# Dummy matmuls on the tensor engine around the input setup, the two layer-norm transposes and the degree counts

A Trainium2 kernel in raw Bass, reviewed for correctness before it was run.

## The reference

~~~python
import numpy as np
import jax
import jax.numpy as jnp
def _softmax(x, axis=-1):
    return jax.nn.softmax(x, axis=axis)
def _gelu(x):
    return jax.nn.gelu(x, approximate=True)
def _silu(x):
    return jax.nn.silu(x)
def _sigmoid(x):
    return jax.nn.sigmoid(x)
def _layernorm(x, axis=-1, eps=1e-05):
    m = jnp.mean(x, axis=axis, keepdims=True)
    v = jnp.var(x, axis=axis, keepdims=True)
    return (x - m) / jnp.sqrt(v + eps)
def _scatter_add(tgt, idx, src, axis=0):
    return tgt.at[idx].add(src)
def _segment_sum(src, seg, n):
    return jax.ops.segment_sum(src, seg, n)
kernel_name = 'mk_gnn_preln_d2_gnn_r32_1899d2'
def setup_inputs(seed: int=0):
    np.random.seed(seed)
    _w = jnp.asarray
    def _rec_inputs():
        import jax
        import jax.numpy as jnp
        _gk = jax.random.key(seed)
        x = -0.000202 + 1 * jax.random.normal(jax.random.fold_in(_gk, 1), (3125, 64), jnp.float32)
        _s = jax.random.randint(jax.random.fold_in(_gk, 2), (50000,), 0, 3125, jnp.int32)
        _d = jax.random.randint(jax.random.fold_in(_gk, 3), (50000,), 0, 3125, jnp.int32)
        _loop = jnp.arange(3125, dtype=jnp.int32)
        src = jnp.concatenate([_s, _d, _loop])
        dst = jnp.concatenate([_d, _s, _loop])
        _o = jnp.argsort(dst, stable=True)
        src = src[_o]
        dst = dst[_o]
        edge_weight = jax.random.uniform(jax.random.fold_in(_gk, 12), (103125,), jnp.float32, 0.0, 0.0625)
        return (x, src, dst, edge_weight)
    x, src, dst, edge_weight = _rec_inputs()
    def _L0_gnn_setup():
        import jax, jax.numpy as jnp
        import numpy as np
        N_NODES = 3125
        N_EDGES = 50000
        F_IN = 64
        F_HID = 64
        CURV = 1.0
        MIN_NORM = 1e-15
        PROJ_EPS = 0.004
        def _artanh(x):
            x = jnp.clip(x, -1.0 + 1e-07, 1.0 - 1e-07)
            return 0.5 * (jnp.log1p(x) - jnp.log1p(-x))
        def _norm(x):
            return jnp.sqrt(jnp.clip(jnp.sum(x * x, axis=-1, keepdims=True), MIN_NORM))
        def proj(x, c):
            maxnorm = (1.0 - PROJ_EPS) / jnp.sqrt(c)
            n = _norm(x)
            return jnp.where(n > maxnorm, x / n * maxnorm, x)
        def expmap0(u, c):
            sc = jnp.sqrt(c)
            n = _norm(u)
            return jnp.tanh(sc * n) * u / (sc * n)
        def logmap0(p, c):
            sc = jnp.sqrt(c)
            n = _norm(p)
            return _artanh(sc * n) * p / (sc * n)
        def mobius_add(x, y, c):
            x2 = jnp.sum(x * x, -1, keepdims=True)
            y2 = jnp.sum(y * y, -1, keepdims=True)
            xy = jnp.sum(x * y, -1, keepdims=True)
            num = (1.0 + 2.0 * c * xy + c * y2) * x + (1.0 - c * x2) * y
            den = 1.0 + 2.0 * c * xy + c * c * x2 * y2
            return num / jnp.clip(den, MIN_NORM)
        def mobius_matvec(M, x, c):
            sc = jnp.sqrt(c)
            xn = _norm(x)
            mx = x @ M.T
            mxn = _norm(mx)
            res = jnp.tanh(mxn / xn * _artanh(sc * xn)) * mx / (mxn * sc)
            zero = jnp.all(mx == 0, axis=-1, keepdims=True)
            return jnp.where(zero, jnp.zeros_like(res), res)
        def hyp_linear(x, W, b, c):
            res = proj(mobius_matvec(W, x, c), c)
            hyp_b = proj(expmap0(b.reshape(1, -1), c), c)
            return proj(mobius_add(res, hyp_b, c), c)
        def hyp_agg(x, src, dst, w, c, n_nodes):
            xt = logmap0(x, c)
            msg = xt[src] * w[:, None]
            agg = jax.ops.segment_sum(msg, dst, num_segments=n_nodes)
            return proj(expmap0(agg, c), c)
        def hyp_act(x, c_in, c_out):
            xt = jax.nn.relu(logmap0(x, c_in))
            return proj(expmap0(xt, c_out), c_out)
        def hgnn_layer(x, W, b, src, dst, w, c_in, c_out, n_nodes):
            h = hyp_linear(x, W, b, c_in)
            h = hyp_agg(h, src, dst, w, c_in, n_nodes)
            return hyp_act(h, c_in, c_out)
        key = jax.random.key(seed)
        ks = jax.random.split(key, 7)
        x = jax.random.normal(ks[0], (N_NODES, F_IN), dtype=jnp.float32)
        edge_index = jax.random.randint(ks[1], (2, N_EDGES), 0, N_NODES, dtype=jnp.int64 if jax.config.jax_enable_x64 else jnp.int32)
        edge_weight = jax.random.uniform(ks[2], (N_EDGES,), dtype=jnp.float32) / 16.0
        W0 = jax.random.normal(ks[3], (F_HID, F_IN), dtype=jnp.float32) * 0.1
        b0 = jax.random.normal(ks[4], (F_HID,), dtype=jnp.float32) * 0.1
        W1 = jax.random.normal(ks[5], (F_HID, F_HID), dtype=jnp.float32) * 0.1
        b1 = jax.random.normal(ks[6], (F_HID,), dtype=jnp.float32) * 0.1
        return {'x': x, 'edge_index': edge_index, 'edge_weight': edge_weight, 'W0': W0, 'b0': b0, 'W1': W1, 'b1': b1}
    _L0_gnn_all = _L0_gnn_setup()
    _L0_gnn_in = {k: v for k, v in _L0_gnn_all.items() if k in ('W0', 'b0', 'W1', 'b1')}
    del _L0_gnn_all
    def _L1_gnn_setup():
        import jax, jax.numpy as jnp
        import numpy as np
        N_NODES = 50000
        N_EDGES = 25000
        D_FEAT = 64
        D_HID = 128
        D_OUT = 64
        key = jax.random.key(seed)
        k1, k2, k3, k4 = jax.random.split(key, 4)
        x = jax.random.normal(k1, (N_NODES, D_FEAT), dtype=jnp.float32)
        edge_index = jax.random.randint(k2, (2, N_EDGES), 0, N_NODES, dtype=jnp.int64)
        W1 = jax.random.normal(k3, (2 * D_FEAT, D_HID), dtype=jnp.float32) / np.sqrt(2 * D_FEAT)
        b1 = jnp.zeros((D_HID,), dtype=jnp.float32)
        W2 = jax.random.normal(k4, (D_HID, D_OUT), dtype=jnp.float32) / np.sqrt(D_HID)
        b2 = jnp.zeros((D_OUT,), dtype=jnp.float32)
        return {'x': x, 'edge_index': edge_index, 'W1': W1, 'b1': b1, 'W2': W2, 'b2': b2}
    _L1_gnn_all = _L1_gnn_setup()
    _L1_gnn_in = {k: v for k, v in _L1_gnn_all.items() if k in ('W1', 'b1', 'W2', 'b2')}
    del _L1_gnn_all
    return {'x': x, 'src': src, 'dst': dst, 'edge_weight': edge_weight, 'L0_gnn_W0': _L0_gnn_in['W0'], 'L0_gnn_b0': _L0_gnn_in['b0'], 'L0_gnn_W1': _L0_gnn_in['W1'], 'L0_gnn_b1': _L0_gnn_in['b1'], 'L1_gnn_W1': _L1_gnn_in['W1'], 'L1_gnn_b1': _L1_gnn_in['b1'], 'L1_gnn_W2': _L1_gnn_in['W2'], 'L1_gnn_b2': _L1_gnn_in['b2']}
def reference(x, src, dst, edge_weight, L0_gnn_W0, L0_gnn_b0, L0_gnn_W1, L0_gnn_b1, L1_gnn_W1, L1_gnn_b1, L1_gnn_W2, L1_gnn_b2):
    import jax
    import jax.numpy as jnp
    def _L0_gnn_ref(x, edge_index, edge_weight, W0, b0, W1, b1):
        import jax, jax.numpy as jnp
        import numpy as np
        N_NODES = 3125
        N_EDGES = 50000
        F_IN = 64
        F_HID = 64
        CURV = 1.0
        MIN_NORM = 1e-15
        PROJ_EPS = 0.004
        def _artanh(x):
            x = jnp.clip(x, -1.0 + 1e-07, 1.0 - 1e-07)
            return 0.5 * (jnp.log1p(x) - jnp.log1p(-x))
        def _norm(x):
            return jnp.sqrt(jnp.clip(jnp.sum(x * x, axis=-1, keepdims=True), MIN_NORM))
        def proj(x, c):
            maxnorm = (1.0 - PROJ_EPS) / jnp.sqrt(c)
            n = _norm(x)
            return jnp.where(n > maxnorm, x / n * maxnorm, x)
        def expmap0(u, c):
            sc = jnp.sqrt(c)
            n = _norm(u)
            return jnp.tanh(sc * n) * u / (sc * n)
        def logmap0(p, c):
            sc = jnp.sqrt(c)
            n = _norm(p)
            return _artanh(sc * n) * p / (sc * n)
        def mobius_add(x, y, c):
            x2 = jnp.sum(x * x, -1, keepdims=True)
            y2 = jnp.sum(y * y, -1, keepdims=True)
            xy = jnp.sum(x * y, -1, keepdims=True)
            num = (1.0 + 2.0 * c * xy + c * y2) * x + (1.0 - c * x2) * y
            den = 1.0 + 2.0 * c * xy + c * c * x2 * y2
            return num / jnp.clip(den, MIN_NORM)
        def mobius_matvec(M, x, c):
            sc = jnp.sqrt(c)
            xn = _norm(x)
            mx = x @ M.T
            mxn = _norm(mx)
            res = jnp.tanh(mxn / xn * _artanh(sc * xn)) * mx / (mxn * sc)
            zero = jnp.all(mx == 0, axis=-1, keepdims=True)
            return jnp.where(zero, jnp.zeros_like(res), res)
        def hyp_linear(x, W, b, c):
            res = proj(mobius_matvec(W, x, c), c)
            hyp_b = proj(expmap0(b.reshape(1, -1), c), c)
            return proj(mobius_add(res, hyp_b, c), c)
        def hyp_agg(x, src, dst, w, c, n_nodes):
            xt = logmap0(x, c)
            msg = xt[src] * w[:, None]
            agg = jax.ops.segment_sum(msg, dst, num_segments=n_nodes)
            return proj(expmap0(agg, c), c)
        def hyp_act(x, c_in, c_out):
            xt = jax.nn.relu(logmap0(x, c_in))
            return proj(expmap0(xt, c_out), c_out)
        def hgnn_layer(x, W, b, src, dst, w, c_in, c_out, n_nodes):
            h = hyp_linear(x, W, b, c_in)
            h = hyp_agg(h, src, dst, w, c_in, n_nodes)
            return hyp_act(h, c_in, c_out)
        src, dst = (edge_index[0], edge_index[1])
        h = proj(expmap0(x, CURV), CURV)
        h = hgnn_layer(h, W0, b0, src, dst, edge_weight, CURV, CURV, N_NODES)
        h = hgnn_layer(h, W1, b1, src, dst, edge_weight, CURV, CURV, N_NODES)
        return h
    def _L1_gnn_ref(x, edge_index, W1, b1, W2, b2):
        import jax, jax.numpy as jnp
        import numpy as np
        N_NODES = 50000
        N_EDGES = 25000
        D_FEAT = 64
        D_HID = 128
        D_OUT = 64
        n = x.shape[0]
        loops = jnp.arange(n, dtype=edge_index.dtype)
        src = jnp.concatenate([edge_index[0], loops])
        dst = jnp.concatenate([edge_index[1], loops])
        edge_features = jnp.concatenate([x[src], x[dst]], axis=-1)
        h = jax.nn.relu(edge_features @ W1 + b1)
        edge_out = h @ W2 + b2
        agg = jax.ops.segment_sum(edge_out, dst, num_segments=n)
        counts = jax.ops.segment_sum(jnp.ones_like(dst, dtype=edge_out.dtype), dst, num_segments=n)
        return agg / jnp.clip(counts, 1.0)[:, None]
    edge_index = jnp.stack([src, dst])
    h = jnp.maximum(_layernorm(x, axis=-1), 0.0)
    x = x + _L0_gnn_ref(h, edge_index, edge_weight, L0_gnn_W0, L0_gnn_b0, L0_gnn_W1, L0_gnn_b1)
    h = jnp.maximum(_layernorm(x, axis=-1), 0.0)
    x = x + _L1_gnn_ref(h, edge_index, L1_gnn_W1, L1_gnn_b1, L1_gnn_W2, L1_gnn_b2)
    return x
_drawn_inputs = setup_inputs
def setup_inputs(seed=0):
    import zlib
    import numpy as np
    out = dict(_drawn_inputs(seed))
    spreads = {'L1_gnn_b1': (0.0, 0.1), 'L1_gnn_b2': (0.0, 0.1)}
    factors = {}
    for name, (base, spread) in spreads.items():
        noise = np.random.default_rng([zlib.crc32(name.encode()), seed]).standard_normal(out[name].shape)
        drawn = base * np.exp(spread * noise) if base else spread * noise
        out[name] = jnp.asarray(drawn.astype(out[name].dtype))
    for name, factor in factors.items():
        out[name] = (out[name] * factor).astype(out[name].dtype)
    return out
~~~

## The kernel before

This version passed the check below.

Parts that the change does not touch are left out, as marked.

~~~python
import concourse.bass as bass
from concourse import mybir
from contextlib import ExitStack
N = 3125
F = 64
HID = 128
E = 103125
PN = 125
NB = N // PN
TE = 128
GT = 16
GE = GT * TE
NG = -(-E // GE)
PAIRS = (NG - 1) // 2
AHEAD = 2
TILES = (NG + AHEAD) * GT
LAST = -(-(E - (NG - 1) * GE) // TE)
NS = 128
FIELDS = 5
CB = 7
EB = 26
DB = EB // 2
ROUNDS = 12
assert NG == 4 * (ROUNDS + 1) - 1
CHUNKS = [range(b, min(b + CB, NB)) for b in range(0, NB, CB)]
W = 72
HW = W // 2
HR = 3 * HW
NV = -(-N // W)
NW = N + W
SECOND = 6
PRIMED = 2
QUADS = [range(b, min(b + 4, NB)) for b in range(0, NB, 4)]
MIN_NORM = 1e-15
MAXNORM = 1.0 - 0.004
CLIP = 1.0 - 1e-07
ARENA = 30928
ARTANH = [1.0 / k for k in (13, 11, 9, 7, 5, 3)]
SMALL = 0.3
def gnn_kernel(nc, x, src_t, dst_t, w_t, dst_row, w0T, b0, w1T, b1, W1, eb1, W2, eb2, out):
    f32, bf16, i32 = mybir.dt.float32, mybir.dt.bfloat16, mybir.dt.int32
    ALU = mybir.AluOpType
    ACT = mybir.ActivationFunctionType
    X = mybir.AxisListType.X
    ctx = ExitStack()
    with ctx:
        def sb(name, shape, dt=f32):
            return ctx.enter_context(nc.sbuf_tensor(name, shape, dt))
        def sem(name):
            return ctx.enter_context(nc.semaphore(name))
        xt_d = nc.dram_tensor("xt_table", (N, F), f32, kind="Internal").ap()
        p_d = nc.dram_tensor("p_table", (N, HID), f32, kind="Internal").ap()
        qf_d = nc.dram_tensor("q_full", (N, HID), f32, kind="Internal").ap()
        off_d = nc.dram_tensor("offset_rows", (NG, GE), bf16, kind="Internal").ap()
        slot_d = nc.dram_tensor("slot_rows", (NG + AHEAD, 2 * EB * NS), bf16, kind="Internal").ap()
        a_d = nc.dram_tensor("adjacency", (NG, 128, NB * W), f32, kind="Internal").ap()
        q_d = nc.dram_tensor("q_table", (NW, 3 * HID), bf16, kind="Internal").ap()
# ... lines 58 to 61 left out
        A = sb("A", [PN, NB, F])
# ... lines 63 to 65 left out
        B = Bw[0:PN, :].rearrange("p (b f) -> p b f", b=NB)
        C = Cw[0:PN, :].rearrange("p (b f) -> p b f", b=NB)
        HT = HTw[0:F + 1, 0:NB * PN].rearrange("f (b p) -> f b p", b=NB)
        aggTw = sb("aggTw", [128, NW])
        RT = sb("RT", [HID, NW])
# ... lines 71 to 78 left out
        ZQ = sb("ZQ", [W, 3 * HID], bf16)
# ... lines 80 to 83 left out
        ones = sb("ones", [128, 128])
        onesb = sb("onesb", [128, 128], bf16)
        before = sb("before", [128, 128], bf16)
        rampi = sb("rampi", [128, 128], i32)
        ramp = sb("ramp", [128, 128])
        rampb = sb("rampb", [128, 128], bf16)
        ramp1b = sb("ramp1b", [128, W], bf16)
        identb = sb("identb", [128, 128], bf16)
        colpi = sb("colpi", [128, 1], i32)
        colp = sb("colp", [128, 1])
# ... lines 94 to 116 left out
        BK = [carve(GT * DB, bf16).rearrange("p (t b) -> p t b", b=EB) for _ in range(2)]
        BP = carve(GT * EB).rearrange("p (t b) -> p t b", b=EB)
        S1 = [carve(GT * NS // 2, bf16).rearrange("p (s t) -> p s t", t=GT) for _ in range(2)]
        GF = [carve(GT * FIELDS * DB, bf16).rearrange("p (t f b) -> p t f b", f=FIELDS, b=EB)
              for _ in range(2)]
        OS = [carve(NB * 64, bf16).rearrange("p (b n) -> p b n", b=NB) for _ in range(2)]
        OD = carve(NB * HW, bf16).rearrange("p (b w) -> p b w", w=W)
        WD = [carve(3 * NB * HW, bf16).rearrange("p (c b w) -> p c b w", c=3, w=W) for _ in range(2)]
        AB = [carve(NB * W).rearrange("p (b w) -> p b w", w=W) for _ in range(2)]
        ABS = AB + [arena[:, i * NB * W:(i + 1) * NB * W].rearrange("p (b w) -> p b w", w=W)
                    for i in range(SECOND - 2)]
        offb = [carve(GT, bf16).rearrange("p (t d) -> p t d", d=2) for _ in range(2)]
        OC = [carve(GT * W // 2, bf16).rearrange("p (t w) -> p t w", w=W) for _ in range(2)]
# ... lines 130 to 134 left out
        PQ = carve(NB * HID)[0:PN].rearrange("p (b h) -> p b h", h=HID)
        P3 = carve(NB * 3 * HID // 2, bf16, PN).rearrange("p (b c h) -> p b c h", c=3, h=HID)
        GP = [carve(GT * HID).rearrange("p (t h) -> p t h", h=HID) for _ in range(2)]
        early = at[0]
        H = [carve(GT * HID).rearrange("p (t h) -> p t h", h=HID) for _ in range(2)]
        O = [carve(GT * W).rearrange("p (t w) -> p t w", w=W) for _ in range(2)]
        dbc = [carve(GE // 2, bf16, HR) for _ in range(2)]
        OT = [[carve(GE // 2, bf16, HR), aggTw[0:HR, 0:GE // 2].bitcast(bf16)],
# ... lines 143 to 157 left out
        RQ = carve(NB * HID, parts=PN).rearrange("p (b h) -> p b h", h=HID)
        at[0] = end - 2 * NB * W - NB * NS
        QF = carve(NB * HID, parts=PN).rearrange("p (b h) -> p b h", h=HID)
        row_i = arena[0:NG, 7 * TILES:7 * TILES + GE].bitcast(i32)
        row_b = arena[0:NG, 7 * TILES + GE:7 * TILES + 3 * GE // 2].bitcast(bf16)
        G = GP[0][:, 0:GT // 2, :].rearrange("p t (a f) -> p (t a) f", a=2)
        M = H[0].rearrange("p t h -> p (t h)")[:, 0:GT * (F + 1)].rearrange("p (t f) -> p t f", t=GT)
# ... lines 165 to 168 left out
        PS = ctx.enter_context(nc.psum_tensor("PS", [128, 4096], f32))
        MU = PS[0:PN, 0:NB * F].rearrange("p (b f) -> p b f", b=NB)
        def bank(n):
            return PS[:, 512 * n:512 * n + 512]
        prefix_ps = bank(0)[:, 0:GT * EB].rearrange("p (t b) -> p t b", b=EB)
        slots_ps = bank(1)[:, 0:FIELDS * EB].rearrange("p (f b) -> p f b", b=EB)
        agg_ps = bank(2)[:, 0:W]
        row_t_ps = bank(3)[0:2 * EB, 0:NS]
        agg2_ps = [bank(4 + k)[:, 0:W] for k in range(2)]
        cnt_ps = bank(3)[0:1, 0:W]
        blocks_ps = [bank(4 + c)[:, 0:len(bs) * W].rearrange("p (b w) -> p b w", w=W)
                     for c, bs in enumerate(CHUNKS)]
        any_ps = bank(6)[:, 0:W]
        r_ps, rs_ps = bank(6)[:, 0:W], bank(7)[:, 0:W]
        ts_ps = [bank(4 + i).rearrange("p (b h) -> p b h", h=HID) for i in range(2)]
        t_ps = [PS[:, 1024 * k:1024 * k + 1024].rearrange("p (t h) -> p t h", h=HID) for k in range(2)]
        fold_ps = [bank(c)[0:F, :] for c in range(7)]
        sums_ps = [PS[0:PN, o:o + NB * F].rearrange("p (b f) -> p b f", b=NB) for o in (2048, 2048 - F)]
        edges_in, x_in, weights_in = sem("edges_in"), sem("x_in"), sem("weights_in")
# ... lines 188 to 265 left out
        def rounds(eng, step):
            step(0, 0, True)
            step(0, 1, False)
            with eng.Fori(1, ROUNDS) as j:
# ... lines 270 to 403 left out
        def _(pool):
# ... lines 405 to 408 left out
            pool.iota(vtabi[:, :], [[W, NV]], base=0, channel_multiplier=0).then_inc(consts_set, 1)
            pool.memset(onesb[:, :], 1.0).then_inc(consts_set, 1)
            pool.memset(before[:, :], 1.0).then_inc(consts_set, 1)
            pool.memset(identb[:, :], 0.0).then_inc(consts_set, 1)
            pool.wait_ge(consts_set, 10)
            pool.affine_select(out=identb[:, :], in_=identb[:, :], compare_op=ALU.not_equal, fill=1.0,
                               base=0, pattern=[[-1, 128]], channel_multiplier=1).then_inc(consts_set, 1)
            pool.affine_select(out=ident[:, :], in_=ident[:, :], compare_op=ALU.not_equal, fill=1.0,
# ... lines 417 to 466 left out
        Y_FUNCS = [ACT.Sqrt, ACT.Tanh, ACT.Sqrt]
        EXP_FUNCS = [ACT.Sqrt, ACT.Tanh, ACT.Sqrt]
        LINEAR_FUNCS = [ACT.Sqrt, ACT.Ln, ACT.Sqrt, ACT.Tanh, ACT.Sqrt]
        LOG_FUNCS = [ACT.Sqrt, ACT.Sqrt, ACT.Ln]
# ... lines 471 to 596 left out
        def _(ve):
# ... lines 598 to 613 left out
            P_ = slice(0, PN)
# ... lines 615 to 886 left out
                    ve.wait_ge(added2, 2 * g + PRIMED)
                    win = aggTw[:, bass.ds(base, W)]
                    nc.vector.tensor_tensor(win, win, agg2_ps[k], ALU.add).then_inc(added2, 1)
                    ve.wait_ge(counted, nth(g))
                    win = degree[:, bass.ds(base, W)]
                    nc.vector.tensor_tensor(win, win, cnt_ps, ALU.add).then_inc(added2, 1)
                second_groups(ve, body)
                ve.wait_ge(added2, 2 * NG + PRIMED)
            def any_order(i):
                dest = RT if i == 2 else aggTw[0:F, :]
                source = any_ps if i == 2 else any_ps[0:F, :]
                if i < 2:
                    if i == 0:
                        ve.wait_ge(agg_cleared, 1)
                    else:
                        ve.wait_ge(folded_ps, 1)
                    ve.memset(aggTw[:, :], 0.0).then_inc(any_cleared, 1)
                    ve.memset(degree, 0.0).then_inc(any_cleared, 1)
                    ve.memset(M[:, :, F:F + 1], 1.0).then_inc(any_cleared, 1)
                    ve.wait_ge(any_cleared, 3 * (i + 1))
                with ve.Fori(0, NG) as g:
                    cols = bass.ds(g * GT, GT)
                    if i == 2:
                        ve.wait_ge(any_rows[i], nth(g - 1))
                        nc.vector.tensor_scalar(idx[1][:, :], dstT[:, cols], 0.0, None, ALU.max)\
                            .then_inc(any_qidx[i], 1)
                        ve.wait_ge(any_gathered_q[i], 16 * GT * (g + 1))
                    ve.wait_ge(any_gathered[i], 16 * GT * (g + 1))
                    ve.wait_ge(any_sum[i], NV * g + PRIMED)
                    if i == 2:
                        nc.vector.tensor_tensor(GP[0], GP[0], GP[1], ALU.add).then_inc(any_dloc[i], 1)
                        ve.wait_ge(any_dloc[i], (NV + 1) * g + 1 + PRIMED)
                        nc.vector.tensor_scalar(H[0], GP[0], 0.0, None, ALU.max).then_inc(any_rows[i], 1)
                    else:
                        nc.vector.tensor_tensor(M[:, :, 0:F], G, wT[:, cols].unsqueeze(2)
                                                .broadcast_to([128, GT, F]), ALU.mult).then_inc(any_rows[i], 1)
                    with ve.Fori(0, NV) as v:
                        n = g * NV + v
                        ve.wait_ge(any_onehot[i], nth(n - 1))
                        nc.vector.tensor_scalar(dloc[0][:, :], dstT[:, cols], vtab[:, bass.ds(v, 1)], None,
                                                ALU.subtract).then_inc(any_dloc[i], 1)
                        ve.wait_ge(any_dloc[i], nth(n + (g + 1 if i == 2 else 0)))
                        ve.wait_ge(any_sum[i], nth(n - 1))
                        for t in range(GT):
                            last = nc.vector.tensor_scalar(O[0][:, t, :], ramp[:, 0:W], dloc[0][:, t:t + 1],
                                                           None, ALU.is_equal)
                        last.then_inc(any_onehot[i], 1)
                        ve.wait_ge(any_sum[i], nth(n))
                        ve.wait_ge(any_added[i], nth(n - 1))
                        if i < 2:
                            win = degree[:, bass.ds(v * W, W)]
                            nc.vector.tensor_tensor(win, win, any_ps[F:F + 1, :], ALU.add)
                        win = dest[:, bass.ds(v * W, W)]
                        nc.vector.tensor_tensor(win, win, source, ALU.add).then_inc(any_added[i], 1)
                ve.wait_ge(any_added[i], nth(NG * NV - 1))
            def check_ranks():
                link(ve.tensor_reduce(flag[:, 2:3], rankT, X, ALU.max))
                ve.tensor_scalar(flag[:, 3:4], flag[:, 2:3], float(NS - 1), None, ALU.is_le).then_inc(ranks_set, 1)
                ve.wait_ge(ranks_ps, 1)
                link(ve.tensor_scalar(flag[:, 4:5], PS[:, 3072:3073], 128.0, None, ALU.is_equal))
                link(ve.tensor_scalar(flag[:, 4:5], flag[:, 4:5], flag[:, 1:2], None, ALU.mult))
                ve.tensor_copy(oki[0:1, 1:2], flag[0:1, 4:5]).then_inc(ranks_checked, 1)
            def act_scales(l):
                ve.sem_inc(sums_set, 1)
                ve.wait_ge(rows_ps, l + 1)
                ask_square()
                squares_ready()
                link(ve.tensor_reduce(row(Q_), B[:, :, :], X, ALU.add))
                link(ve.scalar_tensor_tensor(C[:, :, :], sums_ps[l], 0.0, B[:, :, :], ALU.is_gt, ALU.mult))
                link(ve.tensor_reduce(row(SS), C[:, :, :], X, ALU.add))
                expmap(row(S), row(Q_))
                project(row(S), row(Q_))
                tt(row(T2), row(S), row(S), ALU.mult)
                tt(row(T2), row(T2), row(Q_), ALU.mult)
                norm(row(NX), row(T2))
                artanh_ratio(row(ATN), row(NX))
                tt(row(ATN), row(S), row(ATN), ALU.mult)
                tt(row(T3), row(ATN), row(ATN), ALU.mult)
                tt(row(Q_), row(T3), row(SS), ALU.mult)
                expmap(row(S), row(Q_))
                project(row(S), row(Q_))
                tt(row(S), row(S), row(ATN), ALU.mult)
            for l in range(2):
                linear(l)
                if l == 0:
                    fast = in_order(ve, 0)
                    with ve.If(fast == 1):
                        ve.wait_ge(xt_set, 1)
                        ve.wait_ge(agg_cleared, 1)
                        first_layer()
                    check_ranks()
                    fast = in_order(ve, 1)
                else:
                    with ve.If(fast == 1):
                        ve.wait_ge(xt_set, 2)
                        ve.wait_ge(agg_cleared, 3)
                        second_layer()
                with ve.If(fast == 0):
                    any_order(l)
                act_scales(l)
            link(ve.scalar_tensor_tensor(A[:, :, :], sums_ps[1], 0.0, wide(row(S)), ALU.max, ALU.mult))
            tt(x_sb[:, :, :], x_sb[:, :, :], A[:, :, :], ALU.add)
            layer_norm(A[:, :, :], x_sb[:, :, :])
            ve.sem_inc(norm_in, 1)
            ve.wait_ge(counts_ps, 1)
            link(ve.tensor_copy(row(Z), PS[0:PN, 3584:3584 + NB]))
            ts(row(Z), row(Z), 1.0, ALU.add, 1.0, ALU.max)
            link(ve.reciprocal(row(Z), row(Z)))
            tt(x_sb[:, :, :], x_sb[:, :, :], b2b[P_, :].unsqueeze(1).broadcast_to([PN, NB, F]), ALU.add)
            link(ve.memset(RT[:, N:NW], 0.0))
            ve.wait_ge(p_stored, 16)
            for c in range(2):
                ve.wait_ge(parts_set, 2 * c + 1)
                ve.tensor_tensor(PQ, PQ, P3[:, :, c, :], ALU.subtract).then_inc(rest_set, 1)
                ve.wait_ge(parts_set, 2 * c + 2)
                ve.tensor_tensor(RQ, RQ if c else QF, Q3[:, :, c, :], ALU.subtract).then_inc(rest_set, 1)
            ve.wait_ge(self_set, 1)
            def destinations(j, c):
                i, k, g = step_of(j, c), c, f_group(j, c)
                ve.wait_ge(onehot_set, nth(i - 2))
                nc.vector.tensor_copy(dloc[k][:, :], offT[:, bass.ds(g * GT, GT)]).then_inc(dloc_set, 1)
                ve.wait_ge(dloc_set, nth(i))
                ve.wait_ge(sum_done, nth(i - 2))
                nc.vector.tensor_tensor(O[k], ramp[:, 0:W].unsqueeze(1).broadcast_to([128, GT, W]),
                                        dloc[k][:, :].unsqueeze(2).broadcast_to([128, GT, W]),
                                        ALU.is_equal).then_inc(onehot_set, 1)
                ve.wait_ge(dst_in[k], 8 * (i - k) + 16)
                ve.wait_ge(t_done, nth(2 * (i - 2) + 1))
                for a in range(2):
                    last = nc.vector.tensor_scalar(OT[k][a], dbc[k], halfp[0:HR, a:a + 1], None, ALU.is_equal)
                last.then_inc(onehotT_set, 1)
            def slot_rows(j, c):
                m, k, g = step_of(j, c), c, s_group(j, c)
                ve.wait_ge(slots_in, 80 * (m + 1))
                ve.wait_ge(s_sum_done, nth(m - 2))
                nc.vector.tensor_scalar(OTs[k].rearrange("p b s -> p (b s)"), src_bc, colp[0:PN, :], None,
                                        ALU.is_equal)
                for a in range(2):
                    nc.vector.tensor_scalar(OTd[k][a].rearrange("p b s -> p (b s)"), dst_bc,
                                            halfp[0:HR, 2 + a:3 + a], None, ALU.is_equal)
                nc.vector.tensor_tensor(Os[k], ramp[:, 1:1 + W].unsqueeze(1).broadcast_to([128, NB, W]),
                                        slot_dst[:, bass.ds(g, 1), :].rearrange("p g b -> p (g b)")
                                        .unsqueeze(2).broadcast_to([128, NB, W]),
                                        ALU.is_equal).then_inc(s_onehots_set, 1)
            def add_q(j, c):
                i, k = step_of(j, c), c
                tiles = LAST if is_last(j, c) else GT
                ve.wait_ge(gathered[k], 8 * GT * (i - k) + 16 * tiles)
                for half in range(2):
                    ve.wait_ge(t_done, nth(2 * i + half))
                    part = GP[k][:, 8 * half:8 * half + 8, :]
                    nc.vector.tensor_tensor(part, part, t_ps[half], ALU.add).then_inc(t_added, 1)
            def add_messages(g, q, ps):
                base = window(ve, g)
                ve.wait_ge(rt_added, nth(q - 1))
                win = RT[:, bass.ds(base, W)]
                nc.vector.tensor_tensor(win, win, ps, ALU.add).then_inc(rt_added, 1)
            def add_gathered(j, c):
                ve.wait_ge(sum_done, nth(step_of(j, c)))
                add_messages(f_group(j, c), f_added(j, c), r_ps)
            def add_slots(j, c):
                ve.wait_ge(s_sum_done, nth(step_of(j, c)))
                add_messages(s_group(j, c), s_added(j, c), rs_ps)
            def add_step(j, c, first):
                if not first:
                    add_slots(*back(j, c))
                if not is_last(j, c):
                    if not is_last(*ahead(j, c)):
                        slot_rows(*ahead(j, c))
                    destinations(*ahead(j, c))
                if not first:
                    add_gathered(*back(j, c))
                add_q(j, c)
            with ve.If(fast == 1):
                slot_rows(0, 0)
                destinations(0, 0)
                rounds(ve, add_step)
                add_gathered(ROUNDS, 1)
                ve.wait_ge(rt_added, nth(f_added(ROUNDS, 1)))
            with ve.If(fast == 0):
                any_order(2)
            ve.sem_inc(fin_ps, 1)
            ve.wait_ge(fin_ps, 2)
            tt(A[:, :, :], MU, wide(row(Z)), ALU.mult)
            ve.tensor_tensor(A[:, :, :], A[:, :, :], x_sb[:, :, :], ALU.add).then_inc(fin_set, 1)
        @block.tensor
        def _(pe):
            mm = nc.tensor.matmul
            pe.wait_ge(primed, 1)
            def transposes():
                for b in range(NB):
                    last = nc.tensor.transpose(PS[0:F, 512 * (b // 4) + PN * (b % 4):
                                                  512 * (b // 4) + PN * (b % 4) + PN],
                                               A[:, b, :], ident[0:PN, 0:PN])
                return last
            def product(weights):
                for b in range(NB):
                    last = mm(MU[:, b, :], HT[0:F, b, :], weights, start=True, stop=True)
                return last
            pe.wait_ge(edges_in, 48)
            pe.wait_ge(consts_set, 13)
            pe.wait_ge(vec, 1)
            mm(PS[:, 3584:3584 + NG + AHEAD], ones[0:1, :], dstT[0:1, :].rearrange("p (g t) -> p g t", t=GT)[:, :, 0],
               start=True, stop=True).then_inc(base_ps, 1)
            pe.wait_ge(norm_in, 1)
            mm(PS[:, 3072:3073], ones[:, :], flag[:, 0:1], start=True, stop=True).then_inc(base_ps, 1)
            pe.wait_ge(norm_in, 2)
            pe.wait_ge(table_set, 1)
            transposes().then_inc(ht_ps, 1)
            pe.wait_ge(ht_set, 1)
            pe.wait_ge(weights_in, 16 * 9)
            product(w0_sb[:, :]).then_inc(mu_ps, 1)
            def prefix(g, k):
                pe.wait_ge(bucket_set, nth(g))
                pe.wait_ge(picked, nth(g - 1))
                mm(prefix_ps, before[:, :], BK[k], start=True, stop=False)
                for d in range(1, GT):
                    last = mm(prefix_ps[:, d:GT, :], onesb[:, :], BK[k][:, 0:GT - d, :], start=False,
                              stop=(d == GT - 1))
                last.then_inc(prefix_done, 1)
            def fill_slots(g, k):
                pe.wait_ge(slot1_set, nth(g))
                pe.wait_ge(field_set, nth(g))
                pe.wait_ge(slots_set, nth(g - 1))
                for t in range(GT):
                    last = mm(slots_ps, S1[k][:, :, t], GF[k][:, t, :, :], start=(t == 0), stop=(t == GT - 1))
                last.then_inc(slots_done, 1)
            def blocks(g, k):
                pe.wait_ge(onehots_set, nth(g))
                for c, bs in enumerate(CHUNKS):
                    pe.wait_ge(blocks_set[c], nth(g - 1))
                    for i, b in enumerate(bs):
                        for part in range(3):
                            last = mm(blocks_ps[c][:, i, :], OS[k][:, b, :], WD[k][:, part, b, :],
                                      start=(part == 0), stop=(part == 2))
                    last.then_inc(blocks_done[c], 1)
            def slot_rows(g, k):
                pe.wait_ge(slots_set, nth(g))
                pe.wait_ge(row_set, nth(g - 1))
                mm(row_t_ps, slots[k][:, 0:2, :, 0].rearrange("p f b -> p (f b)"), identb[:, :], start=True, stop=True)\
                    .then_inc(row_done, 1)
            def apply(done, sums, adjacency):
                for b in range(NB):
                    half = slice(F * (b % 2), F * (b % 2) + F)
                    last = mm(sums[half, :], A[:, b, :], adjacency[0:PN, b, :], start=(b < 2), stop=(b >= NB - 2))
                last.then_inc(done, 1)
            def first_apply(g, k):
                pe.wait_ge(blocks_set[-1], nth(g))
                pe.wait_ge(added, nth(g - 1))
                apply(applied, agg_ps, AB[k])
            def first_body(g, k, n):
                prefix(g + 2, k)
                fill_slots(g + 1, 1 - k)
                if not (isinstance(g, int) and g == 0):
                    first_apply(g - 1, 1 - k)
                slot_rows(g + 1, 1 - k)
                blocks(g, k)
            def second_body(g, blocks_at, n, k):
                pe.wait_ge(a_in[blocks_at], 16 * (n + 1))
                if not (isinstance(g, int) and g < 2):
                    pe.wait_ge(added2, 2 * g - 3 + PRIMED)
                apply(applied2, agg2_ps[k], ABS[blocks_at])
                pe.wait_ge(cone_set, nth(g))
                pe.wait_ge(added2, 2 * g + PRIMED)
                for t in range(GT):
                    last = mm(cnt_ps, onesb[:, 0:1], OC[k][:, t, :], start=(t == 0), stop=(t == GT - 1))
                last.then_inc(counted, 1)
            def any_order(i):
                with pe.Fori(0, NG) as g:
                    with pe.Fori(0, NV) as v:
                        n = g * NV + v
                        pe.wait_ge(any_rows[i], nth(g))
                        pe.wait_ge(any_onehot[i], nth(n))
                        pe.wait_ge(any_added[i], nth(n - 1))
                        for t in range(GT):
                            last = mm(any_ps if i == 2 else any_ps[0:F + 1, :],
                                      H[0][:, t, :] if i == 2 else M[:, t, :], O[0][:, t, :],
                                      start=(t == 0), stop=(t == GT - 1))
                        last.then_inc(any_sum[i], 1)
            for l in range(2):
                if l == 0:
                    fast = in_order(pe, 0)
                    with pe.If(fast == 1):
                        prefix(0, 0)
                        prefix(1, 1)
                        fill_slots(0, 0)
                        slot_rows(0, 0)
                        pe.wait_ge(xt_set, 1)
                        groups(pe, first_body)
                        first_apply(NG - 1, 0)
                        pe.wait_ge(row_set, nth(NG))
                    pe.wait_ge(ranks_set, 1)
                    mm(PS[:, 3072:3073], ones[:, :], flag[:, 3:4], start=True, stop=True).then_inc(ranks_ps, 1)
                    fast = in_order(pe, 1)
                else:
                    with pe.If(fast == 1):
                        pe.wait_ge(xt_set, 2)
                        second_groups(pe, second_body)
                with pe.If(fast == 0):
                    any_order(l)
                blocks = aggTw[:, 0:N].rearrange("f (p b) -> f b p", b=NB)
                pe.wait_ge(sums_set, l + 1)
                if l == 0:
                    for c in range(0, N, 500):
                        n = min(500, N - c)
                        last = mm(fold_ps[c // 500][:, 0:n], ident2[:, :], aggTw[:, c:c + n], start=True, stop=True)
                    last.then_inc(folded_ps, 1)
                    pe.wait_ge(ht_set, 2)
                for b in range(NB):
                    last = mm(sums_ps[l][:, b, :], blocks[:, b, :], ident2[:, :], start=True, stop=True)
                last.then_inc(rows_ps, 1)
                if l == 0:
                    product(w1_sb[:, :]).then_inc(mu_ps, 1)
            for b in range(NB):
                last = mm(PS[0:PN, 3584 + b:3585 + b], degree[:, 0:N].rearrange("f (p b) -> f b p", b=NB)[:, b, :],
                          ones[0:1, 0:1], start=True, stop=True)
            last.then_inc(counts_ps, 1)
            pe.wait_ge(norm_in, 3)
            transposes().then_inc(h1_ps, 1)
            pe.wait_ge(ht_set, 3)
            for b in range(NB):
                last = mm(PS[0:PN, HID * b:HID * b + HID], HT[0:F, b, :], W1a[:, :], start=True, stop=True)
            last.then_inc(p_ps, 1)
            pe.wait_ge(p_set, 1)
            for b in range(NB):
                last = mm(PS[0:PN, HID * b:HID * b + HID], HT[:, b, :], W1b[:, :], start=True, stop=True)
            last.then_inc(q_ps, 1)
            pe.wait_ge(q_set, 1)
            for c in range(0, NB, 4):
                n = min(4, NB - c)
                o = PS[:, 128 * c:128 * c + PN * n]
                last = mm(o, W1ab[:, :], HT[:, c:c + n, :].rearrange("f b p -> f (b p)"), start=True, stop=True)
            last.then_inc(self_ps, 1)
            pe.wait_ge(self_set, 1)
            def spread_q(j, c):
                i, k = step_of(j, c), c
                pe.wait_ge(onehotT_set, nth(i))
                pe.wait_ge(qwin_in[k], 24 * (i - k) + 48)
                for half in range(2):
                    pe.wait_ge(t_added, nth(2 * (i - 1) + half))
                    for e in range(8):
                        t = 8 * half + e
                        for a in range(2):
                            last = mm(t_ps[half][:, e, :], OT[k][a][:, TE * t:TE * t + TE], qw[k][:, a, :],
                                      start=(a == 0), stop=(a == 1))
                    last.then_inc(t_done, 1)
            def sum_gathered(j, c):
                i, k = step_of(j, c), c
                pe.wait_ge(onehot_set, nth(i))
                pe.wait_ge(relu_set, nth(2 * i + 1))
                if not (isinstance(j, int) and i == 0):
                    pe.wait_ge(rt_added, nth(f_added(*back(j, c))))
                tiles = LAST if is_last(j, c) else GT
                for t in range(tiles):
                    last = mm(r_ps, H[k][:, t, :], O[k][:, t, :], start=(t == 0), stop=(t == tiles - 1))
                last.then_inc(sum_done, 1)
            def spread_slots(j, c, q):
                m, k, n = step_of(j, c), c, len(QUADS)
                if q == 0:
                    pe.wait_ge(s_onehots_set, nth(m))
                    pe.wait_ge(slots_in, 80 * (m + 1))
                pe.wait_ge(s_relu_set, nth(n * m + (q - 2 if q > 1 else -1)))
                for i, b in enumerate(QUADS[q]):
                    for part in range(3):
                        mm(ts_ps[q % 2][:, i, :], OTs[k][:, b, :], P3[:, b, part, :], start=(part == 0), stop=False)
                    for a in range(2):
                        last = mm(ts_ps[q % 2][:, i, :], OTd[k][a][:, b, :], qs[k][:, a, :],
                                  start=False, stop=(a == 1))
                last.then_inc(s_t_done, 1)
            def sum_slots(j, c, q):
                m, k, n = step_of(j, c), c, len(QUADS)
                if q == 0 and not (isinstance(j, int) and m == 0):
                    pe.wait_ge(rt_added, nth(s_added(*back(j, c))))
                pe.wait_ge(s_relu_set, nth(n * m + q))
                for b in QUADS[q]:
                    last = mm(rs_ps, Hs[:, b, :], Os[k][:, b, :], start=(b == 0), stop=(b == NB - 1))
                if q == n - 1:
                    last.then_inc(s_sum_done, 1)
            def sum_step(j, c, first):
                if not is_last(j, c):
                    for q in range(4):
                        spread_slots(j, c, q)
                        if q:
                            sum_slots(j, c, q - 1)
                if not first:
                    sum_gathered(*back(j, c))
                spread_q(j, c)
                if not is_last(j, c):
                    for q in range(4, len(QUADS)):
                        spread_slots(j, c, q)
                        sum_slots(j, c, q - 1)
                    sum_slots(j, c, len(QUADS) - 1)
            with pe.If(fast == 1):
                pe.wait_ge(p3_set, 1)
                rounds(pe, sum_step)
                sum_gathered(ROUNDS, 1)
            with pe.If(fast == 0):
                any_order(2)
            pe.wait_ge(fin_ps, 1)
            for b in range(NB):
                last = mm(MU[:, b, :], RT[:, 0:N].rearrange("f (p b) -> f b p", b=NB)[:, b, :], W2_sb[:, :],
                          start=True, stop=True)
            last.then_inc(fin_ps, 1)
def kernel(**inputs):
    import numpy as np
    import concourse.bacc as bacc
    from concourse.bass_utils import run_bass_kernel_spmd as run
    def tiles(a, fill):
        flat = np.concatenate([np.asarray(a), np.full(TILES * TE - E, fill, np.asarray(a).dtype)])
        return flat, np.ascontiguousarray(flat.reshape(TILES, TE).T)
    dst_row, dst_t = tiles(inputs["dst"], -1)
    given = [
        ("x", inputs["x"]), ("src", tiles(inputs["src"], 0)[1]), ("dst", dst_t),
        ("weight", tiles(inputs["edge_weight"], 0)[1]), ("dst_row", dst_row),
        ("w0T", np.asarray(inputs["L0_gnn_W0"]).T), ("b0", inputs["L0_gnn_b0"]),
        ("w1T", np.asarray(inputs["L0_gnn_W1"]).T), ("b1", inputs["L0_gnn_b1"]),
        ("eW1", inputs["L1_gnn_W1"]), ("eb1", inputs["L1_gnn_b1"]),
        ("eW2", inputs["L1_gnn_W2"]), ("eb2", inputs["L1_gnn_b2"]),
    ]
    nc = bacc.Bacc("TRN2", target_bir_lowering=False, num_devices=1)
    arrays, args = {}, []
    for name, a in given:
        a = np.ascontiguousarray(a)
        arrays[f"in_{name}"] = a
        args.append(nc.dram_tensor(f"in_{name}", a.shape, mybir.dt.from_np(a.dtype), kind="ExternalInput").ap())
    args.append(nc.dram_tensor("out", (N, F), mybir.dt.float32, kind="ExternalOutput").ap())
    gnn_kernel(nc, *args)
    r = run(nc, [arrays], core_ids=[0])
    return r.results[0]["out"]
~~~

## The change

The tensor engine sits idle while the vector engine computes layer norms and while the transposed rows are copied out of PSUM, so its clock gate falls back to half rate. The change adds a helper, `filler(n, at_bank)`, that issues short bf16 matmuls of constants into a chosen PSUM bank. It is called in four waiting stretches: 180 and 30 matmuls around the first transposes, and 350 and 30 around the second. The results are never read, and the products that follow should start with a warm array.

~~~diff
--- before.py
+++ after.py
@@ -1078,8 +1078,11 @@
                     last = nc.tensor.transpose(PS[0:F, 512 * (b // 4) + PN * (b % 4):
                                                   512 * (b // 4) + PN * (b % 4) + PN],
                                                A[:, b, :], ident[0:PN, 0:PN])
                 return last
+            def filler(n, at_bank):
+                for _ in range(n):
+                    mm(bank(at_bank)[:, 0:128], onesb[:, :], identb[:, :], start=True, stop=True)
             def product(weights):
                 for b in range(NB):
                     last = mm(MU[:, b, :], HT[0:F, b, :], weights, start=True, stop=True)
                 return last
@@ -1089,11 +1092,13 @@
             mm(PS[:, 3584:3584 + NG + AHEAD], ones[0:1, :], dstT[0:1, :].rearrange("p (g t) -> p g t", t=GT)[:, :, 0],
                start=True, stop=True).then_inc(base_ps, 1)
             pe.wait_ge(norm_in, 1)
             mm(PS[:, 3072:3073], ones[:, :], flag[:, 0:1], start=True, stop=True).then_inc(base_ps, 1)
+            filler(180, 5)
             pe.wait_ge(norm_in, 2)
             pe.wait_ge(table_set, 1)
             transposes().then_inc(ht_ps, 1)
+            filler(30, 7)
             pe.wait_ge(ht_set, 1)
             pe.wait_ge(weights_in, 16 * 9)
             product(w0_sb[:, :]).then_inc(mu_ps, 1)
             def prefix(g, k):
@@ -1200,10 +1205,12 @@
             for b in range(NB):
                 last = mm(PS[0:PN, 3584 + b:3585 + b], degree[:, 0:N].rearrange("f (p b) -> f b p", b=NB)[:, b, :],
                           ones[0:1, 0:1], start=True, stop=True)
             last.then_inc(counts_ps, 1)
+            filler(350, 1)
             pe.wait_ge(norm_in, 3)
             transposes().then_inc(h1_ps, 1)
+            filler(30, 7)
             pe.wait_ge(ht_set, 3)
             for b in range(NB):
                 last = mm(PS[0:PN, HID * b:HID * b + HID], HT[0:F, b, :], W1a[:, :], start=True, stop=True)
             last.then_inc(p_ps, 1)
~~~

## The check

The check is the build for the chip, then a run in the instruction-level simulator with its race detector on. The run must end, and the outputs must be finite and agree with the reference within bounds. The ways it can end:

A. it passes
B. a data race: two accesses to the same memory (SBUF, PSUM or DRAM) that nothing orders, a PSUM bank conflict among them
C. a semaphore race: a wait that different increments can meet, or an increment or clear that is not ordered with a wait and can change what the wait sees
D. deadlock or hang: instructions wait on each other for ever, whether the build finds the cycle, the simulator stops, or the run times out
E. NaN or inf turns up in an output or on the way
F. wrong values: finite, but they differ from the reference by more than the check allows
G. a read of memory that was never written or still holds another tile's data, or an access out of bounds
H. the build refuses the kernel: no space, an operand or instruction that the hardware rules do not allow, or a check of the builder such as low-precision accumulation
I. the chip stops the program with an error

## The review, before the run

The filler adds no semaphore operations. The questions are therefore whether its operands are ready, and whether each target range `bank(k)[:, 0:128]` is free on every engine when the PE reaches it.

**Operands.** `onesb` and `identb` are written by Pool before it makes `ident`. The PE has passed `pe.wait_ge(consts_set, 13)`, which already guards `ident`. Both are [128, 128] bf16 and the output is 128 fp32 columns inside one bank, so shapes and dtypes are legal. `start=True, stop=True` leaves no accumulation group open.

**Semaphore counts.** The `.then_inc` calls stay on the real matmuls and transposes, and no wait value moves. The filler cannot deadlock, because it waits on nothing.

**`filler(180, 5)`, columns 2560:2688.** The PSUM data here is the base row in bank 7 and the flag sum at column 3072 in bank 6. Bank 5 is next written by `transposes()` on the same engine. This is safe.

**First `filler(30, 7)`, columns 3584:3712.** It overwrites the base row at `PS[:, 3584:3584 + NG + AHEAD]`, which is 53 columns. The flag matmul needs offsets derived from that row, and the PE has passed `norm_in` 1 and 2. The first transposes fill banks 0 to 6, so their readers do not meet bank 7. The read of the base row is in omitted code, but it very probably precedes `norm_in` 2.

**`filler(350, 1)`, columns 512:640.** During this stretch the other engines read `sums_ps[1]`, columns 1984:3584, in banks 3 to 6. Bank 1 was last read as `MU` in `linear(1)`, before the vector engine's second `sums_set` increment, which the PE has waited for. This is safe.

**Second `filler(30, 7)`.** This place deserves the least trust. Just before it the PE writes the degree counts to `PS[0:PN, 3584 + b:3585 + b]` for b = 0 to 24, which is columns 3584:3609 of bank 7. It signals `counts_ps`, runs the bank-1 filler, waits for `norm_in` 3, transposes, and then writes all 128 partitions of columns 3584:3712. The counts lie wholly inside that range.

The reader is the vector engine, in this order:
- `layer_norm(A[:, :, :], x_sb[:, :, :])`
- `ve.sem_inc(norm_in, 1)`
- `ve.wait_ge(counts_ps, 1)`
- `link(ve.tensor_copy(row(Z), PS[0:PN, 3584:3584 + NB]))`

The third `norm_in` increment is issued before the copy, so `pe.wait_ge(norm_in, 3)` says nothing about the read. `counts_ps` orders the counts matmul before the read, but does not order the read before a later write. `transposes()` has no wait, and `pe.wait_ge(ht_set, 3)` comes after the filler. No chain leads from the copy to the filler's write: this is an unordered write after read on the same bytes.

It is also a same-bank access by two engines, which the Trainium skill's PSUM page says raises a collision error instead of being arbitrated.

The old code was sound here. The p and q products span columns 0:3200 and the self product ends at 3197, so all stay in banks 0 to 6. Bank 7 was not reused until the edge phase, well after the copy.

By time, the copy probably wins, because it is issued right after `norm_in` while 25 transposes stand before the filler. The values may therefore come out right. If the filler won, every count would read 1.0, the column sum of the identity. A race detector that follows semaphore order reports it either way.

**Numerics and NaN.** All filler inputs are finite, and nothing is read unwritten.

Chances: A 6%, B 88%, C 1%, D 1%, E 0.5%, F 2%, G 0.5%, H 0.5%, I 0.5%.

Forecast: B.

## The result

The version failed with a data race.

~~~text
PsumBankConflict: PSUM bank conflict (core 0): PE WRITE(PS) and the earlier DVE READ(PS) both use PSUM bank 7, partitions 0-31, and nothing orders them: the earlier instruction is DVE instruction #1164 and engine PE is only synchronized with DVE instructions through #1163. Two engines may not access one 2048-byte PSUM bank within the same 32-partition quadrant at the same time, reads included and whether or not their bytes overlap (here partitions 0-124 on DVE and 0-127 on PE): the bank is one single-ported RAM per partition and the hardware does not arbitrate. On trn2 the NEFF runs to completion and NRT reports TRAINIUM_NC_ERROR_TYPE_PSUM_COLLISION (NRT_EXEC_COMPLETED_WITH_ERR, code 1004), a colliding read can return corrupted data and a colliding Activation or DVE write is mostly dropped; measured for every pairing of a PE write, an Activation read or write and a DVE read or write in one block, clean across quadrants and across banks. Order the two with a semaphore wait, or put them on different banks. (neuron-cc's scheduler fences such pairs, in a pass concourse does not run; Tile serializes the accesses to each PSUM bank.)
Prior Instruction I-3788 : DVE TensorCopy wait:S[counts_ps]>=1 out=[dt.float32@rows_set+150:[[300, 125], [1, 25]]] in=[dt.float32@PS_set+3584:[[4096, 125], [1, 25]]]  update:S[vec]++1
Current Instruction I-6749 :  PE Matmult out=[dt.float32@PS_set+3584:[[4096, 128], [1, 128]]] in=[dt.bfloat16@identb_set:[[128, 128], [1, 128]], dt.bfloat16@onesb_set:[[128, 128], [1, 128]]] start_tensor_calc=True stop_tensor_calc=True tile_size=(128, 128) tile_position=(0, 0) 
~~~

## The repair

A later version passed the same check. Against the failing version:

~~~diff
--- before.py
+++ after.py
@@ -1091,19 +1091,18 @@
             pe.wait_ge(vec, 1)
             mm(PS[:, 3584:3584 + NG + AHEAD], ones[0:1, :], dstT[0:1, :].rearrange("p (g t) -> p g t", t=GT)[:, :, 0],
                start=True, stop=True).then_inc(base_ps, 1)
             pe.wait_ge(norm_in, 1)
             mm(PS[:, 3072:3073], ones[:, :], flag[:, 0:1], start=True, stop=True).then_inc(base_ps, 1)
             filler(180, 5)
             pe.wait_ge(norm_in, 2)
             pe.wait_ge(table_set, 1)
             transposes().then_inc(ht_ps, 1)
-            filler(30, 7)
             pe.wait_ge(ht_set, 1)
             pe.wait_ge(weights_in, 16 * 9)
             product(w0_sb[:, :]).then_inc(mu_ps, 1)
             def prefix(g, k):
                 pe.wait_ge(bucket_set, nth(g))
                 pe.wait_ge(picked, nth(g - 1))
                 mm(prefix_ps, before[:, :], BK[k], start=True, stop=False)
                 for d in range(1, GT):
                     last = mm(prefix_ps[:, d:GT, :], onesb[:, :], BK[k][:, 0:GT - d, :], start=False,
@@ -1203,19 +1202,18 @@
                 if l == 0:
                     product(w1_sb[:, :]).then_inc(mu_ps, 1)
             for b in range(NB):
                 last = mm(PS[0:PN, 3584 + b:3585 + b], degree[:, 0:N].rearrange("f (p b) -> f b p", b=NB)[:, b, :],
                           ones[0:1, 0:1], start=True, stop=True)
             last.then_inc(counts_ps, 1)
             filler(350, 1)
             pe.wait_ge(norm_in, 3)
             transposes().then_inc(h1_ps, 1)
-            filler(30, 7)
             pe.wait_ge(ht_set, 3)
             for b in range(NB):
                 last = mm(PS[0:PN, HID * b:HID * b + HID], HT[0:F, b, :], W1a[:, :], start=True, stop=True)
             last.then_inc(p_ps, 1)
             pe.wait_ge(p_set, 1)
             for b in range(NB):
                 last = mm(PS[0:PN, HID * b:HID * b + HID], HT[:, b, :], W1b[:, :], start=True, stop=True)
             last.then_inc(q_ps, 1)
             pe.wait_ge(q_set, 1)
~~~

## Which parts matter

Each of these was run through the same check:

- only the part of the repair at lines 1100 to 1100 (from `filler(30, 7)`) of the failing version: failed with a data race, as before
- only the part of the repair at lines 1212 to 1212 (from `filler(30, 7)`) of the failing version: passed the check

## Why

The fault is the second `filler(30, 7)`, the one after `transposes().then_inc(h1_ps, 1)`. It writes `bank(7)[:, 0:128]`, which is columns 3584 to 3711 on 128 partitions.

Bank 7 is still in use there. A little earlier the PE wrote the degree counts to `PS[0:PN, 3584 + b:3585 + b]` for b = 0 to 24, which is columns 3584 to 3608, and signalled `counts_ps`. The vector engine reads them with `link(ve.tensor_copy(row(Z), PS[0:PN, 3584:3584 + NB]))`.

The vector engine's code order is:
- `ve.sem_inc(norm_in, 1)`
- `ve.wait_ge(counts_ps, 1)`
- the copy

The PE's code order is:
- counts, with `counts_ps`
- `filler(350, 1)`
- `pe.wait_ge(norm_in, 3)`
- transposes
- `filler(30, 7)`
- `pe.wait_ge(ht_set, 3)`

`counts_ps` orders the counts before the copy. Nothing orders the copy before the filler. The last PE wait in front of the filler is on `norm_in`, which the vector engine raises before the copy, and the wait on `ht_set` comes too late. The message says the same: PE is synchronized with DVE "through #1163", while the copy is #1164.

The two instructions printed identify the site. The earlier one is the copy with `wait:S[counts_ps]>=1`, reading 25 columns from `PS_set+3584`. The later one is a matmul of `identb_set` and `onesb_set` writing 128 columns from `PS_set+3584`. Both filler calls on bank 7 produce that write, but only the second follows the counts. The bytes overlap here, though the rule would object to any unordered use of the same bank and quadrant by the two engines.

The repair deletes both `filler(30, 7)` calls, and the runs of parts separate them. Deleting only the second (line 1212) passed. Deleting only the first (line 1100) failed with a data race, as before. The second deletion therefore does all the work. The first has nothing to do with this failure. Its call raised nothing in the passing run, and it also wrote bank 7.

Deleting the second call is a cure. The p and q products reach column 3199 and the self product column 3196, all in banks 0 to 6. The next PE write to bank 7 in the code shown is `rs_ps` in `sum_slots`. It follows waits on `s_onehots_set`, which the vector engine raises after the copy. In the fallback `any_ps` lies in bank 6.

The cost is that the array may cool again during the wait on `ht_set`. The transposes fill banks 0 to 6, so the filler could not simply move to another bank. Keeping it on bank 7 would need something that orders the completion of the copy before it, such as a wait (not run).

The evidence does not settle which of the two accesses came first in simulated time beyond the tool naming the read as the earlier one, nor what the fillers gain in speed.

## On a chip

It could do harm. The Trainium skill's PSUM page says two engines on one bank and quadrant at once raise an error that ends the run with status 1004, and a colliding read may return wrong data; a filler that ran wholly before the copy would, by the code, leave 1.0 in place of every count. Whether the two would meet in practice depends on timing, and no chip run is shown.

## The review in hindsight

The review was right and named both instructions that the tool printed. The deciding step was to place `ve.sem_inc(norm_in, 1)` before the copy in the vector engine's code. From that it concluded that `pe.wait_ge(norm_in, 3)` "says nothing about the read", and that `ht_set` comes after the filler.

It also kept the two `filler(30, 7)` calls apart, and the runs of parts bear that out. For the first call it could rely only on "very probably", because the read of the base row is in lines left out. The passing run with that call still in place closes the doubt as far as the check goes.

## What to carry to other kernels

Instructions whose results nobody reads still write PSUM, so every target bank needs the same ownership check as a real output: who wrote it last, who still reads it, and which wait proves that the read is over. A semaphore raised by the reading engine can order only what stands before the increment, so look for reads placed after it. The Trainium skill's PSUM page makes bank and 32-partition quadrant the unit of this check, so choosing other columns of the same bank in the same quadrants does not help.
